# A change to a kernel

A Trainium2 kernel in raw Bass. Each change is traced through the code before it is run; then its result is given, and at the end why.

## The inputs

The reference program's inputs, by name, type and shape:

~~~text
r_user_features: int32 [512, 1]
r_candidate_features: int32 [512, 1]
r_recent_features: int32 [512, 50]
L0_rec_user_emb: float32 [12500, 128]
L0_rec_cand_emb: float32 [2500, 128]
L0_rec_recent_emb: float32 [50, 2500, 128]
L0_rec_gru_W_ih: float32 [384, 128]
L0_rec_gru_W_hh: float32 [384, 128]
L0_rec_gru_b_ih: float32 [384]
L0_rec_gru_b_hh: float32 [384]
L0_rec_att_W1: float32 [512, 32]
L0_rec_att_b1: float32 [32]
L0_rec_att_a1: float32 []
L0_rec_att_W2: float32 [32, 32]
L0_rec_att_b2: float32 [32]
L0_rec_att_a2: float32 []
L0_rec_att_W3: float32 [32, 1]
L0_rec_att_b3: float32 [1]
L0_rec_aug_Wr: float32 [256, 128]
L0_rec_aug_br: float32 [128]
L0_rec_aug_Wu: float32 [256, 128]
L0_rec_aug_bu: float32 [128]
L0_rec_aug_Wh: float32 [256, 128]
L0_rec_aug_bh: float32 [128]
L0_rec_dnn_W1: float32 [384, 128]
L0_rec_dnn_b1: float32 [128]
L0_rec_bn1_g: float32 [128]
L0_rec_bn1_b: float32 [128]
L0_rec_dnn_a1: float32 []
L0_rec_dnn_W2: float32 [128, 64]
L0_rec_dnn_b2: float32 [64]
L0_rec_bn2_g: float32 [64]
L0_rec_bn2_b: float32 [64]
L0_rec_dnn_a2: float32 []
L0_rec_dnn_W3: float32 [64, 1]
L0_rec_dnn_b3: float32 [1]
~~~

## The kernel

This version passes the check below. Parts that the changes do not touch are left out, as marked.

~~~python
import concourse.bass as bass
from concourse import mybir
from contextlib import ExitStack
B = 512
P = 128
NC = B // P
T = 50
CANDS = 2500
USERS = 12500
H2 = 64
A = 32
G = P // A
LAG = 5
FIRST = LAG + 1
RING = 8
AHEAD = 4
LOOPS = (T - FIRST - AHEAD) // RING
WHOLE = T - LAG
HALVES = (slice(0, B // 2), slice(B // 2, B))
EPS = 1e-5
(IH_R, IH_Z, IH_N, HH_R, HH_Z, HH_N, AUG_R, AUG_U, AUG_H, BN1_G, BN1_B, ATT_B1, ATT_B2,
 BN2_G, BN2_B, ATT_A1, ATT_A2, DNN_A1, DNN_A2, ATT_B3, DNN_B3, SMALL) = range(22)
(W_IR, W_IZ, W_IN, W_HR, W_HZ, W_HN, W_ARX, W_AUX, W_AHX, W_ARH, W_AUH, W_AHH,
 W_DU, W_DC, W_DH, WEIGHTS) = range(16)
SPLIT = W_AHH
INPUT = W_IN + 1
def recommender(nc, recent_idx, user_idx, cand_idx, user_emb, cand_emb, recent_emb,
# ... lines 28 to 31 left out
    ALU = mybir.AluOpType
    ACT = mybir.ActivationFunctionType
    with ExitStack() as ctx:
        def sb(name, shape, dt=fp32):
            return ctx.enter_context(nc.sbuf_tensor(name, shape, dt))
        def sem(name):
            return ctx.enter_context(nc.semaphore(name))
# ... lines 39 to 43 left out
        bias_z = sb("bias_z", [P, 1])
# ... lines 45 to 56 left out
        identity = sb("identity", [P, P])
# ... lines 58 to 66 left out
        fix_idx = sb("fix_idx", [P, 2, NC], i32)
        rows = sb("rows", [P, RING, NC, P])
        fix_rows = sb("fix_rows", [P, 2, NC, P])
        x_hi = sb("x_hi", [P, 2, B], fp32r)
        x_lo = sb("x_lo", [P, 2, B], fp32r)
        user_t = sb("user_t", [P, B])
        cand_t = sb("cand_t", [P, B])
# ... lines 74 to 81 left out
        zh = sb("zh", [P, B])
        zn = sb("zn", [P, B])
        hc = sb("hc", [P, G, B])
# ... lines 85 to 92 left out
        score_all = sb("score_all", [P, 2, G, B])
        score_dram = nc.dram_tensor("score_dram", [G, B], fp32, kind="Internal").ap()
# ... lines 95 to 97 left out
        ar = sb("ar", [P, B])
        au = sb("au", [P, B])
        su = sb("su", [P, B])
        rh = sb("rh", [P, B])
        hhat = sb("hhat", [P, B])
        keep = sb("keep", [P, B])
        take = sb("take", [P, B])
        dy = sb("dy", [P, B])
        dn = sb("dn", [P, B])
        stats = sb("stats", [P, 2, 6])
        aggr = sb("aggr", [P, 2])
        eps = sb("eps", [P, 1])
        pace = sb("pace", [P, 1])
        table_touch = sb("table_touch", [P, 1])
        std = sb("std", [P, 1])
        rstd = sb("rstd", [P, 1])
# ... lines 114 to 119 left out
        def bank(name):
            return ctx.enter_context(nc.psum_tensor(name, [P, B], fp32))
        ps_r, ps_z, ps_nx, ps_nh = bank("ps_r"), bank("ps_z"), bank("ps_nx"), bank("ps_nh")
        ps_x, ps_att, ps_au = bank("ps_x"), bank("ps_att"), bank("ps_au")
        ps_a = bank("ps_a")
# ... lines 125 to 129 left out
        idx_step, idx_ready, idx_copied = map(sem, ("idx_step", "idx_ready", "idx_copied"))
        gathered = [sem(f"gathered{s}") for s in range(RING)]
        fix_gathered = [sem("user_gathered"), sem("cand_gathered")]
        paced = sem("paced")
        aug_zeroed, table_loaded = map(sem, ("aug_zeroed", "table_loaded"))
        setup_step, w_ready, bias_ready, gru_zeroed = map(
            sem, ("setup_step", "w_ready", "bias_ready", "gru_zeroed"))
        fix_turned, fix_copied, cand_done, att_c_ready, att_w_ready = map(
            sem, ("fix_turned", "fix_copied", "cand_done", "att_c_ready", "att_w_ready"))
        x_turned, x_hi_ready, x_lo_ready = map(sem, ("x_turned", "x_hi_ready", "x_lo_ready"))
        nx_done, r_done, nh_done, z_done = map(sem, ("nx_done", "r_done", "nh_done", "z_done"))
        r_ready, z_ready, n_ready = map(sem, ("r_ready", "z_ready", "n_ready"))
        rhn_ready, n_pre_ready, zh_ready, zn_ready = map(sem, ("rhn_ready", "n_pre_ready", "zh_ready", "zn_ready"))
        h_ready, h_hi_ready, h_lo_ready, hc_ready = map(sem, ("h_ready", "h_hi_ready", "h_lo_ready", "hc_ready"))
        att1_done, att2_done, att3_done = map(sem, ("att1_done", "att2_done", "att3_done"))
# ... lines 145 to 147 left out
        spread = [sem(f"spread{j}") for j in range(G)]
        ar_done, au_done, ah_done = map(sem, ("ar_done", "au_done", "ah_done"))
        ar_ready, au_ready, hhat_ready = map(sem, ("ar_ready", "au_ready", "hhat_ready"))
        ah_hi_ready, ah_lo_ready = map(sem, ("ah_hi_ready", "ah_lo_ready"))
        rh_ready, su_ready, keep_ready, take_ready, ah_ready, constants_set = map(
            sem, ("rh_ready", "su_ready", "keep_ready", "take_ready", "ah_ready", "constants_set"))
# ... lines 154 to 156 left out
        def col(c, parts=P):
            return sm[0:parts, c:c + 1]
        def exists(i, k):
            return 0 <= RING * i + k < T if isinstance(i, int) else True
        def count(eng, semaphore, value):
            if not isinstance(value, int) or value > 0:
                eng.wait_ge(semaphore, value)
        def ends_group(i, k):
            return exists(i, k) and (k % G == G - 1 or (isinstance(i, int) and RING * i + k == T - 1))
        def scores_at_once(i, k):
            return ends_group(i, k - 1) and exists(i, k) and not opening(i, k)
        def scores_later(i, k):
            return ends_group(i, k - 2) and not scores_at_once(i, k - 1)
        def group(i, k):
            return (RING // G) * i + k // G
        def opening(i, k):
            return isinstance(i, int) and RING * i + k < LAG
        def pieces(gru):
            if gru:
                return ((slice(0, B), ps_a, ps_a),)
            return (HALVES[0], ps_a, ps_nh), (HALVES[1], ps_z, ps_nx)
        def aug_count(s, piece=1):
            if isinstance(s, int) and s >= WHOLE:
                return WHOLE + 2 * (s - WHOLE) + piece + 1
            return s + 1
        def run(eng, step):
            for k in range(FIRST):
                step(0, k)
            with eng.Fori(0, LOOPS) as i:
                for k in range(FIRST, FIRST + RING):
                    step(i, k)
            for k in range(FIRST, T + LAG - RING * LOOPS):
                step(LOOPS, k)
        LEFT, RIGHT = HALVES
# ... lines 191 to 193 left out
        def _(sp):
            sp.dma_start(idx_raw[:, 0:T, :], recent_idx).then_inc(idx_loaded, 16)
            sp.dma_start(fix_raw[:, 0, :], user_idx).then_inc(fix_idx_loaded, 16)
            sp.dma_start(fix_raw[:, 1, :], cand_idx).then_inc(fix_idx_loaded, 16)
            sp.dma_start(w[:, 0:INPUT, :], weights[:, 0:INPUT, :]).then_inc(input_w_loaded, 16)
            sp.dma_start(w[:, INPUT:SPLIT, :], weights[:, INPUT:SPLIT, :]).then_inc(w_loaded, 16)
            sp.dma_start(sm[:], small).then_inc(small_loaded, 16)
            sp.dma_start(w[:, SPLIT:WEIGHTS, :], weights[:, SPLIT:WEIGHTS, :]).then_inc(rest_w_loaded, 16)
            sp.dma_start(w1[:], att_w1).then_inc(att_loaded, 16)
            sp.dma_start(d2[:], dnn_w2).then_inc(dnn_loaded, 16)
            sp.dma_start(d3[:], dnn_w3).then_inc(dnn_loaded, 16)
            sp.dma_start(bias_rows[:], dnn_bias).then_inc(dnn_loaded, 16)
            sp.wait_ge(diag_cleared, 2)
            for j in range(G):
                block_j = slice(A * j, A * (j + 1))
                sp.dma_start(w2_diag[block_j, block_j], att_w2).then_inc(att_loaded, 16)
                sp.dma_start(w3_diag[block_j, j:j + 1], att_w3).then_inc(att_loaded, 16)
            for g in range(-(-T // G)):
                sp.wait_ge(score_ready, g + 1)
                for j in range(G):
                    count(sp, spread[j], 16 * g)
                sp.dma_start(score_dram, score[:]).then_inc(score_stored, 16)
                sp.wait_ge(score_stored, 16 * g + 16)
                count(sp, su_ready, G * g - G)
                for j in range(min(G, T - G * g)):
                    sp.dma_start(score_all[:, g % 2, j, :], score_dram[j:j + 1, :].broadcast_to([P, B]))\
                        .then_inc(spread[j], 16)
            sp.wait_ge(y_ready, 2)
            sp.dma_start(out, y[:]).then_inc(stored, 16)
            sp.wait_ge(stored, 16)
        @block.gpsimd
        def _(pool):
            nc.gpsimd.iota(idx_off[:], pattern=[[CANDS, T + 2], [0, NC]], base=0,
                           channel_multiplier=0).then_inc(offsets_made, 1)
            nc.gpsimd.memset(identity[:], 0.0).then_inc(identity_step, 1)
            pool.wait_ge(identity_step, 1)
            nc.gpsimd.affine_select(out=identity[:], in_=identity[:], compare_op=ALU.not_equal, fill=1.0,
                                    base=0, pattern=[[-1, P]], channel_multiplier=1).then_inc(identity_step, 1)
            def place_indices(i, k):
                half = (k // AHEAD) % 2
                if not (isinstance(i, int) and RING * i + k < 2 * AHEAD):
                    last = k - AHEAD - 1
                    pool.wait_ge(gathered[last % RING], 16 * NC * (i + last // RING + 1))
                nc.gpsimd.tensor_copy(idx_now[:, half], idx_all[:, bass.ds(RING * i + k, AHEAD), :])\
                    .then_inc(idx_copied, 1)
            def gather(i, k, chunks=range(NC)):
                for c in chunks:
                    nc.gpsimd.indirect_dma_start(
                        rows[:, k % RING, c, :], None, recent_emb,
                        bass.IndirectOffsetOnAxis(ap=idx_now[:, (k // AHEAD) % 2, k % AHEAD, c:c + 1], axis=0))\
                        .then_inc(gathered[k % RING], 16)
            def gather_fixed(f, table):
                for c in range(NC):
                    nc.gpsimd.indirect_dma_start(
                        fix_rows[:, f, c, :], None, table,
                        bass.IndirectOffsetOnAxis(ap=fix_idx[:, f, c:c + 1], axis=0)).then_inc(fix_gathered[f], 16)
            pool.wait_ge(idx_ready, 1)
            place_indices(0, 0)
            pool.wait_ge(idx_copied, 1)
            gather(0, 0)
            pool.wait_ge(idx_ready, 3)
            place_indices(0, AHEAD)
            pool.wait_ge(idx_copied, 2)
            for k in range(1, AHEAD):
                gather(0, k)
            gather_fixed(1, cand_emb)
            def step(i, k):
                t = RING * i + k
                if (k + 1) % AHEAD == 0 and exists(i, k + 1 + AHEAD):
                    place_indices(i, k + 1 + AHEAD)
                    pool.wait_ge(idx_copied, (RING // AHEAD) * i + (k + 1) // AHEAD + 2)
                if exists(i, k + AHEAD):
                    if not opening(i, k):
                        pool.wait_ge(h_ready, t)
                        count(pool, paced, t - LAG)
                        nc.gpsimd.tensor_tensor(pace[:], identity[:, 0:1], identity[:, 0:1], ALU.mult).then_inc(paced, 1)
                    elif k == AHEAD:
                        pool.wait_ge(h_ready, 1)
                    gather(i, k + AHEAD)
                if isinstance(i, int) and t == T - AHEAD:
                    gather_fixed(0, user_emb)
            run(pool, step)
        @block.scalar
        def _(act):
            def split_x(i, k):
                act.wait_ge(x_turned, RING * i + k + 1)
                nc.scalar.activation(x_hi[:, k % 2, :], ps_x[:], ACT.Copy).then_inc(x_hi_ready, 1)
            act.wait_ge(constants_set, 1)
            nc.scalar.activation(table_touch[:], eps[:], ACT.Sigmoid).then_inc(table_loaded, 1)
            act.wait_ge(table_loaded, 1)
            split_x(0, 0)
            act.wait_ge(small_loaded, 16)
            act.wait_ge(bias_ready, 4)
            def make_score(g):
                act.wait_ge(att3_done, g + 1)
                count(act, score_stored, 16 * g)
                nc.scalar.activation(score[:], ps_att[0:G, :], ACT.Sigmoid, bias=col(ATT_B3, G))\
                    .then_inc(score_ready, 1)
            def step(i, k):
                t = RING * i + k
                s = t - LAG
                gru, aug = exists(i, k), exists(i, k - LAG)
                if isinstance(i, int) and t == T:
                    act.wait_ge(fix_turned, 2)
                    nc.scalar.activation(user_t[:], ps_x[:], ACT.Copy).then_inc(fix_copied, 1)
                if not opening(i, k) and exists(i, k + 1):
                    split_x(i, k + 1)
                if gru:
                    act.wait_ge(r_done, t + 1)
                    nc.scalar.activation(r[:], ps_r[:], ACT.Sigmoid, bias=bias_r[:]).then_inc(r_ready, 1)
                    if exists(i, k - 1 - LAG):
                        act.wait_ge(ah_ready, s)
                        nc.scalar.activation(ah_hi[:], ah[:, (k - 1 - LAG) % 2, :], ACT.Copy).then_inc(ah_hi_ready, 1)
                if opening(i, k) and k == G - 1:
                    act.wait_ge(fix_turned, 1)
                    nc.scalar.activation(cand_t[:], ps_att[:], ACT.Copy).then_inc(fix_copied, 1)
                if scores_later(i, k):
                    make_score(group(i, k - 2))
                if gru:
                    act.wait_ge(z_done, t + 1)
                    nc.scalar.activation(z[:], ps_z[:], ACT.Sigmoid, bias=bias_z[:]).then_inc(z_ready, 1)
                if opening(i, k) and k == 0:
                    split_x(0, 1)
                if gru:
                    act.wait_ge(n_pre_ready, t + 1)
                    nc.scalar.activation(n[:], n_pre[:], ACT.Tanh, bias=col(IH_N)).then_inc(n_ready, 1)
                if opening(i, k) and k < LAG - 1:
                    split_x(i, k + 2)
                if aug:
                    for p, (cols, reset, _) in enumerate(pieces(gru)):
                        act.wait_ge(ar_done, aug_count(s, p))
                        nc.scalar.activation(ar[:, cols], reset[:, cols], ACT.Sigmoid, bias=col(AUG_R)).then_inc(ar_ready, 1)
                if aug:
                    act.wait_ge(au_done, s + 1)
                    nc.scalar.activation(au[:], ps_au[:], ACT.Sigmoid, bias=col(AUG_U)).then_inc(au_ready, 1)
                if gru:
                    act.wait_ge(h_ready, t + 1)
                    nc.scalar.activation(h_hi[:, k % RING, :], h[:, k % RING, :], ACT.Copy).then_inc(h_hi_ready, 1)
                if ends_group(i, k - 1):
                    act.wait_ge(att2_done, group(i, k - 1) + 1)
                    nc.scalar.activation(att_p2[:], ps_att[:], ACT.Relu, bias=col(ATT_B2)).then_inc(p2_ready, 1)
                    nc.scalar.activation(att_n2[:], ps_att[:], ACT.Relu, bias=att_nb2[:], scale=-1.0).then_inc(n2_ready, 1)
                if aug:
                    for p, (cols, _, candidate) in enumerate(pieces(gru)):
                        act.wait_ge(ah_done, aug_count(s, p))
                        nc.scalar.activation(hhat[:, cols], candidate[:, cols], ACT.Tanh, bias=col(AUG_H))\
                            .then_inc(hhat_ready, 1)
                if scores_at_once(i, k):
                    make_score(group(i, k - 1))
# ... lines 343 to 354 left out
        def _(dve):
# ... lines 356 to 362 left out
            def idx_op(ins):
                nonlocal steps
                steps += 1
                ins.then_inc(idx_step, 1)
                dve.wait_ge(idx_step, steps)
# ... lines 368 to 391 left out
            def split_x(i, k):
                dve.wait_ge(x_hi_ready, RING * i + k + 1)
                nc.vector.tensor_tensor(x_lo[:, k % 2, :], ps_x[:], x_hi[:, k % 2, :].bitcast(fp32),
                                        ALU.subtract).then_inc(x_lo_ready, 1)
# ... lines 396 to 405 left out
            split_x(0, 0)
            def product(i, k):
                dve.wait_ge(h_ready, RING * i + k + 1)
                nc.vector.tensor_tensor(hc[:, k % G, :], h[:, k % RING, :], cand_t[:], ALU.mult).then_inc(hc_ready, 1)
            def scale_rest():
                dve.wait_ge(dnn_loaded, 48)
                for f, a in enumerate((DNN_A1, DNN_A2)):
                    last = nc.vector.tensor_scalar(rest[:, f:f + 1], col(a), -1.0, 1.0, ALU.mult, ALU.add)
                last.then_inc(rest_made, 1)
                dve.wait_ge(rest_made, 1)
                nc.vector.tensor_scalar(d2_rest[:], d2[:], rest[:, 0:1], None, ALU.mult)
                nc.vector.tensor_scalar(d3_rest[:], d3[:], rest[0:H2, 1:2], None, ALU.mult).then_inc(rest_made, 1)
            def step(i, k):
# ... lines 419 to 421 left out
                slot = k % RING
                if isinstance(i, int) and t == T + 1:
                    scale_rest()
                if not opening(i, k) and exists(i, k + 1):
                    split_x(i, k + 1)
                if gru:
                    dve.wait_ge(nh_done, t + 1)
# ... lines 429 to 436 left out
                    dve.wait_ge(rhn_ready, t + 1)
                    nc.vector.tensor_tensor(n_pre[:], ps_nx[:], rhn[:], ALU.add).then_inc(n_pre_ready, 1)
                if opening(i, k) and k == 0:
                    split_x(0, 1)
                if gru:
                    dve.wait_ge(z_ready, t + 1)
                    nc.vector.tensor_tensor(zh[:], z[:], h[:, (k - 1) % RING, :], ALU.mult).then_inc(zh_ready, 1)
                    if opening(i, k) and k == G - 1:
                        dve.wait_ge(fix_copied, 1)
                        product(i, 0)
# ... lines 447 to 456 left out
                                                   op0=ALU.max, op1=ALU.add).then_inc(o1_ready, 1)
                if gru:
                    dve.wait_ge(n_ready, t + 1)
                    nc.vector.scalar_tensor_tensor(out=zn[:], in0=z[:], scalar=1.0, in1=n[:],
                                                   op0=ALU.subtract, op1=ALU.mult).then_inc(zn_ready, 1)
                if aug:
                    old = ah[:, (k - LAG - 1) % 2, :]
                    for p, (cols, _, _) in enumerate(pieces(gru)):
                        dve.wait_ge(ar_ready, aug_count(s, p))
                        count(dve, ah_ready, aug_count(s - 1))
                        nc.vector.tensor_tensor(rh[:, cols], ar[:, cols], old[:, cols], ALU.mult).then_inc(rh_ready, 1)
                if gru:
                    dve.wait_ge(zh_ready, t + 1)
                    dve.wait_ge(zn_ready, t + 1)
                    nc.vector.tensor_tensor(h[:, slot, :], zh[:], zn[:], ALU.subtract).then_inc(h_ready, 1)
                if gru and not opening(i, k):
                    if k % G == 0:
                        dve.wait_ge(att1_done, group(i, k))
                    product(i, k)
                if opening(i, k) and k < LAG - 1:
                    split_x(i, k + 2)
                if gru:
                    dve.wait_ge(h_ready, t + 1)
                    dve.wait_ge(h_hi_ready, t + 1)
                    nc.vector.tensor_tensor(h_lo[:, slot, :], h[:, slot, :], h_hi[:, slot, :].bitcast(fp32),
# ... lines 482 to 487 left out
                if ends_group(i, k - 1):
                    dve.wait_ge(p2_ready, g + 1)
                    dve.wait_ge(n2_ready, g + 1)
                    nc.vector.scalar_tensor_tensor(out=att_o2[:], in0=att_n2[:], scalar=att_na2[:], in1=att_p2[:],
                                                   op0=ALU.mult, op1=ALU.add).then_inc(o2_ready, 1)
                if aug:
                    new = ah[:, (k - LAG) % 2, :]
                    dve.wait_ge(spread[(k - LAG) % G], 16 * group(i, k - LAG) + 16)
                    dve.wait_ge(au_ready, s + 1)
                    nc.vector.tensor_tensor(su[:], au[:], score_all[:, ((k - LAG) // G) % 2, (k - LAG) % G, :],
                                            ALU.mult).then_inc(su_ready, 1)
                    for p, (cols, _, _) in enumerate(pieces(gru)):
                        dve.wait_ge(su_ready, s + 1)
                        nc.vector.scalar_tensor_tensor(out=keep[:, cols], in0=su[:, cols], scalar=1.0, in1=old[:, cols],
                                                       op0=ALU.subtract, op1=ALU.mult).then_inc(keep_ready, 1)
                    for p, (cols, _, _) in enumerate(pieces(gru)):
                        dve.wait_ge(hhat_ready, aug_count(s, p))
                        nc.vector.tensor_tensor(take[:, cols], su[:, cols], hhat[:, cols], ALU.mult).then_inc(take_ready, 1)
                    for p, (cols, _, _) in enumerate(pieces(gru)):
                        dve.wait_ge(keep_ready, aug_count(s, p))
                        dve.wait_ge(take_ready, aug_count(s, p))
                        nc.vector.tensor_tensor(new[:, cols], take[:, cols], keep[:, cols], ALU.subtract).then_inc(ah_ready, 1)
                if opening(i, k) and k >= G - 1:
                    if k % G == 0:
                        dve.wait_ge(att1_done, group(i, k))
                    product(i, k)
            run(dve, step)
# ... lines 515 to 542 left out
        def _(pe):
            mm = nc.tensor.matmul
            def turn(src, ps, semaphore):
                for c in range(NC):
                    last = nc.tensor.transpose(ps[:, c * P:(c + 1) * P], src[:, c, :], identity[:])
                last.then_inc(semaphore, 1)
            def turn_x(i, k):
                pe.wait_ge(gathered[k % RING], 16 * NC * (i + k // RING + 1))
                turn(rows[:, k % RING], ps_x, x_turned)
            def exact(ps, block_, hi, lo, start, stop, cols=slice(0, B)):
                mm(ps[:, cols], w_hi[:, block_, :], hi[:, cols], start=start, stop=False)
                mm(ps[:, cols], w_lo[:, block_, :], hi[:, cols], start=False, stop=False)
                return mm(ps[:, cols], w_hi[:, block_, :], lo[:, cols], start=False, stop=stop)
            def input_gate(i, k, ps, block_, read, closed):
                pe.wait_ge(x_lo_ready, RING * i + k + 1)
                count(pe, read, RING * i + k)
                return exact(ps, block_, x_hi[:, k % 2, :], x_lo[:, k % 2, :], True, closed)
# ... lines 560 to 566 left out
            pe.wait_ge(w_ready, 2)
            pe.wait_ge(x_lo_ready, 1)
            exact(ps_r, W_IR, x_hi[:, 0, :], x_lo[:, 0, :], False, True).then_inc(r_done, 1)
            exact(ps_z, W_IZ, x_hi[:, 0, :], x_lo[:, 0, :], False, True).then_inc(z_done, 1)
            exact(ps_nx, W_IN, x_hi[:, 0, :], x_lo[:, 0, :], True, True).then_inc(nx_done, 1)
            mm(ps_au[:], w[:, W_HN, :], h[:, RING - 1, :], start=True, stop=True)
            turn_x(0, 1)
            for _ in range(2):
                mm(ps_au[:], w[:, W_HN, :], h[:, RING - 1, :], start=True, stop=True)
            pe.wait_ge(att_w_ready, 1)
            pe.wait_ge(rest_w_loaded, 16)
            pe.wait_ge(aug_zeroed, 3)
            def attention_1(i, k):
                states = [(k - k % G + j) % RING for j in range(G)]
                tiles = [ps_att[A * j:A * (j + 1), :] for j in range(G)]
                count(pe, score_ready, group(i, k))
                pe.wait_ge(hc_ready, RING * i + k + 1)
                for tile, state in zip(tiles, states):
                    mm(tile, w1_hs[:], h[:, state, :], start=True, stop=False)
                for j, tile in enumerate(tiles):
                    last = mm(tile, w1[:, 3, :], hc[:, j, :], start=False, stop=True)
                last.then_inc(att1_done, 1)
            def attention_2(i, k):
                pe.wait_ge(o1_ready, group(i, k) + 1)
                mm(ps_att[:], w2_diag[:], att_o1[:], start=True, stop=True).then_inc(att2_done, 1)
            def attention_3(i, k):
                pe.wait_ge(o2_ready, group(i, k) + 1)
                mm(ps_att[0:G, :], w3_diag[:], att_o2[:], start=True, stop=True).then_inc(att3_done, 1)
# ... lines 595 to 618 left out
            def steady_step(i, k):
# ... lines 620 to 628 left out
                pe.wait_ge(rhn_ready, t)
                exact(ps_nh, W_HN, hi, lo, True, True).then_inc(nh_done, 1)
                if scores_later(i, k):
                    attention_3(i, k - 2)
                exact(ps_z, W_HZ, hi, lo, False, True).then_inc(z_done, 1)
                input_gate(i, k, ps_nx, W_IN, n_pre_ready, True).then_inc(nx_done, 1)
                if ends_group(i, k - 1):
                    attention_1(i, k - 1)
                count(pe, hhat_ready, s)
                exact(ps_a, W_ARX, state_hi, state_lo, True, False)
                count(pe, ah_hi_ready, s)
                mm(ps_a[:], w_hi[:, W_ARH, :], ah_hi[:], start=False, stop=False)
                mm(ps_a[:], w_lo[:, W_ARH, :], ah_hi[:], start=False, stop=False)
                count(pe, ah_lo_ready, s)
                mm(ps_a[:], w_hi[:, W_ARH, :], ah_lo[:], start=False, stop=True).then_inc(ar_done, 1)
                count(pe, au_ready, s)
                exact(ps_au, W_AUX, state_hi, state_lo, True, False)
                exact(ps_au, W_AUH, ah_hi[:], ah_lo[:], False, True).then_inc(au_done, 1)
                if ends_group(i, k - 1):
                    attention_2(i, k - 1)
                if exists(i, k + 1):
                    input_gate(i, k + 1, ps_r, W_IR, r_ready, False)
                pe.wait_ge(ar_ready, s + 1)
                exact(ps_a, W_AHX, state_hi, state_lo, True, False)
                pe.wait_ge(rh_ready, s + 1)
                mm(ps_a[:], w[:, W_AHH, :], rh[:], start=False, stop=True).then_inc(ah_done, 1)
                if exists(i, k + 1):
                    input_gate(i, k + 1, ps_z, W_IZ, z_ready, False)
                if exists(i, k + 2):
                    pe.wait_ge(x_lo_ready, t + 2)
                    turn_x(i, k + 2)
                if scores_at_once(i, k):
                    attention_3(i, k - 1)
            def closing_step(i, k):
                t = RING * i + k
                s = t - LAG
                halves = pieces(False)
                old = ah[:, (k - LAG - 1) % 2, :]
                state_hi, state_lo = h_hi[:, (k - LAG) % RING, :], h_lo[:, (k - LAG) % RING, :]
                if t == T:
                    pe.wait_ge(fix_gathered[0], 16 * NC)
                    turn(fix_rows[:, 0], ps_x, fix_turned)
                if t == T + 1:
                    pe.wait_ge(fix_copied, 2)
                    pe.wait_ge(dnn_loaded, 48)
                    pe.wait_ge(constants_set, 2)
                    for cols, ps in ((LEFT, ps_r), (RIGHT, ps_x)):
                        mm(ps[:, cols], bias_rows[:, 0:P], ones[:, cols], start=True, stop=False)
                        mm(ps[:, cols], w[:, W_DU, :], user_t[:, cols], start=False, stop=False)
                        mm(ps[:, cols], w[:, W_DC, :], cand_t[:, cols], start=False, stop=False)
                pe.wait_ge(au_ready, s)
                exact(ps_au, W_AUX, state_hi, state_lo, True, False)
                if scores_later(i, k):
                    attention_3(i, k - 2)
                pe.wait_ge(hhat_ready, WHOLE)
                pe.wait_ge(ar_ready, aug_count(s - 1))
                for cols, reset, _ in halves:
                    exact(reset, W_ARX, state_hi, state_lo, True, False, cols)
                if ends_group(i, k - 1):
# ... lines 688 to 701 left out
            def step(i, k):
                if opening(i, k):
                    opening_step(i, k)
                elif exists(i, k):
                    steady_step(i, k)
                else:
                    closing_step(i, k)
            run(pe, step)
            def keep_warm(times):
                for _ in range(times):
                    mm(ps_nh[:, LEFT], w[:, W_DH, :], cand_t[:, LEFT], start=True, stop=True)
# ... lines 713 to 735 left out
def kernel(**inputs):
# ... lines 737 to 740 left out
    def rows_of(a, n):
        return a.reshape(n, P, a.shape[1]).transpose(1, 0, 2)
    def chunks(idx):
        return np.ascontiguousarray(idx.reshape(NC, P, -1).transpose(1, 2, 0))
# ... lines 745 to 754 left out
    for c, a in ((IH_R, x["gru_b_ih"][0:P]), (IH_Z, x["gru_b_ih"][P:2 * P]), (IH_N, x["gru_b_ih"][2 * P:]),
# ... lines 756 to 758 left out
                 (ATT_B1, np.tile(x["att_b1"], G)), (ATT_B2, np.tile(x["att_b2"], G)),
# ... lines 760 to 782 left out
    aps = {name: nc.dram_tensor(name, a.shape, mybir.dt.from_np(a.dtype), kind="ExternalInput").ap()
           for name, a in arrays.items()}
    out = nc.dram_tensor("out", (1, B), mybir.dt.float32, kind="ExternalOutput").ap()
# ... lines 786 to 789 left out
~~~

## The check

Each version is built for the chip and then run in the instruction-level simulator with its race detector on. The run must end, and the outputs must be finite and agree with the reference within bounds. A version can fail by a data race, a semaphore race, a deadlock, NaN or inf, wrong values, a read of memory that it has not written, or a refusal by the build. The simulator fills memory that was never written with NaN and refuses most reads of bytes that still belong to an earlier tile.

## Change 1, to the kernel above

~~~diff
--- before.py
+++ after.py
@@ -16,6 +16,9 @@
 AHEAD = 4
 LOOPS = (T - FIRST - AHEAD) // RING
 WHOLE = T - LAG
+TURNED = LAG + 3
+SLOTS = 4
+SQUARE = 32
 HALVES = (slice(0, B // 2), slice(B // 2, B))
 EPS = 1e-5
 (IH_R, IH_Z, IH_N, HH_R, HH_Z, HH_N, AUG_R, AUG_U, AUG_H, BN1_G, BN1_B, ATT_B1, ATT_B2,
@@ -67,6 +70,9 @@
         fix_idx = sb("fix_idx", [P, 2, NC], i32)
         rows = sb("rows", [P, RING, NC, P])
         fix_rows = sb("fix_rows", [P, 2, NC, P])
+        x_dram = nc.dram_tensor("x_dram", [SLOTS, B, P], fp32, kind="Internal").ap()
+        x_square = sb("x_square", [P, SLOTS, B])
+        x_t = sb("x_t", [P, 2, B])
         x_hi = sb("x_hi", [P, 2, B], fp32r)
         x_lo = sb("x_lo", [P, 2, B], fp32r)
         user_t = sb("user_t", [P, B])
@@ -107,7 +113,6 @@
         stats = sb("stats", [P, 2, 6])
         aggr = sb("aggr", [P, 2])
         eps = sb("eps", [P, 1])
-        pace = sb("pace", [P, 1])
         table_touch = sb("table_touch", [P, 1])
         std = sb("std", [P, 1])
         rstd = sb("rstd", [P, 1])
@@ -130,7 +135,8 @@
         idx_step, idx_ready, idx_copied = map(sem, ("idx_step", "idx_ready", "idx_copied"))
         gathered = [sem(f"gathered{s}") for s in range(RING)]
         fix_gathered = [sem("user_gathered"), sem("cand_gathered")]
-        paced = sem("paced")
+        x_stored = sem("x_stored")
+        x_squared = [sem(f"x_squared{j}") for j in range(SLOTS)]
         aug_zeroed, table_loaded = map(sem, ("aug_zeroed", "table_loaded"))
         setup_step, w_ready, bias_ready, gru_zeroed = map(
             sem, ("setup_step", "w_ready", "bias_ready", "gru_zeroed"))
@@ -171,6 +177,12 @@
             return (RING // G) * i + k // G
         def opening(i, k):
             return isinstance(i, int) and RING * i + k < LAG
+        def starts_group(i, k):
+            return k % G == 0
+        def by_pe(i, k):
+            return isinstance(i, int) and RING * i + k < TURNED
+        def homed(i, k):
+            return exists(i, k) and not (isinstance(i, int) and RING * i + k == T - 1)
         def pieces(gru):
             if gru:
                 return ((slice(0, B), ps_a, ps_a),)
@@ -208,7 +220,7 @@
                 block_j = slice(A * j, A * (j + 1))
                 sp.dma_start(w2_diag[block_j, block_j], att_w2).then_inc(att_loaded, 16)
                 sp.dma_start(w3_diag[block_j, j:j + 1], att_w3).then_inc(att_loaded, 16)
-            for g in range(-(-T // G)):
+            def spread_scores(g):
                 sp.wait_ge(score_ready, g + 1)
                 for j in range(G):
                     count(sp, spread[j], 16 * g)
@@ -218,6 +230,22 @@
                 for j in range(min(G, T - G * g)):
                     sp.dma_start(score_all[:, g % 2, j, :], score_dram[j:j + 1, :].broadcast_to([P, B]))\
                         .then_inc(spread[j], 16)
+            def square_x(t):
+                slot = t % SLOTS
+                sp.wait_ge(gathered[t % RING], 16 * NC * (t // RING + 1))
+                if t >= TURNED + SLOTS:
+                    sp.wait_ge(x_turned, t - SLOTS + 1)
+                sp.dma_start(x_dram[slot].rearrange("(c p) d -> p c d", p=P), rows[:, t % RING]).then_inc(x_stored, 16)
+                sp.wait_ge(x_stored, 16 * (t - TURNED + 1))
+                source = x_dram[slot].rearrange("(c b) (i d) -> i b c d", b=SQUARE, d=SQUARE)
+                for j in range(P // SQUARE):
+                    sp.dma_start(x_square[SQUARE * j:SQUARE * (j + 1), slot, :].rearrange("b (c d) -> b c d", d=SQUARE),
+                                 source[j]).then_inc(x_squared[slot], 16)
+            for t in range(TURNED - AHEAD, T + LAG):
+                if t % G == 0:
+                    spread_scores(t // G - 1)
+                if TURNED <= t + AHEAD < T:
+                    square_x(t + AHEAD)
             sp.wait_ge(y_ready, 2)
             sp.dma_start(out, y[:]).then_inc(stored, 16)
             sp.wait_ge(stored, 16)
@@ -257,27 +285,41 @@
             for k in range(1, AHEAD):
                 gather(0, k)
             gather_fixed(1, cand_emb)
+            def split_x(i, k):
+                pool.wait_ge(x_hi_ready, RING * i + k + 1)
+                nc.gpsimd.tensor_tensor(x_lo[:, k % 2, :], x_t[:, k % 2, :], x_hi[:, k % 2, :].bitcast(fp32),
+                                        ALU.subtract).then_inc(x_lo_ready, 1)
+            def product(i, k):
+                if k % G == 0:
+                    pool.wait_ge(att1_done, group(i, k))
+                pool.wait_ge(h_ready, RING * i + k + 1)
+                nc.gpsimd.tensor_tensor(hc[:, k % G, :], h[:, k % RING, :], cand_t[:], ALU.mult).then_inc(hc_ready, 1)
             def step(i, k):
                 t = RING * i + k
                 if (k + 1) % AHEAD == 0 and exists(i, k + 1 + AHEAD):
                     place_indices(i, k + 1 + AHEAD)
                     pool.wait_ge(idx_copied, (RING // AHEAD) * i + (k + 1) // AHEAD + 2)
                 if exists(i, k + AHEAD):
-                    if not opening(i, k):
-                        pool.wait_ge(h_ready, t)
-                        count(pool, paced, t - LAG)
-                        nc.gpsimd.tensor_tensor(pace[:], identity[:, 0:1], identity[:, 0:1], ALU.mult).then_inc(paced, 1)
-                    elif k == AHEAD:
+                    if opening(i, k) and k == AHEAD:
                         pool.wait_ge(h_ready, 1)
-                    gather(i, k + AHEAD)
+                    gather(i, k + AHEAD, range(0, 2))
+                if exists(i, k - 1) and not opening(i, k - 1):
+                    product(i, k - 1)
+                if exists(i, k + AHEAD):
+                    gather(i, k + AHEAD, range(2, 3))
+                if exists(i, k + 1) and not by_pe(i, k + 1):
+                    split_x(i, k + 1)
+                if exists(i, k + AHEAD):
+                    gather(i, k + AHEAD, range(3, NC))
                 if isinstance(i, int) and t == T - AHEAD:
                     gather_fixed(0, user_emb)
             run(pool, step)
         @block.scalar
         def _(act):
             def split_x(i, k):
+                source = ps_x[:] if by_pe(i, k) else x_t[:, k % 2, :]
                 act.wait_ge(x_turned, RING * i + k + 1)
-                nc.scalar.activation(x_hi[:, k % 2, :], ps_x[:], ACT.Copy).then_inc(x_hi_ready, 1)
+                nc.scalar.activation(x_hi[:, k % 2, :], source, ACT.Copy).then_inc(x_hi_ready, 1)
             act.wait_ge(constants_set, 1)
             nc.scalar.activation(table_touch[:], eps[:], ACT.Sigmoid).then_inc(table_loaded, 1)
             act.wait_ge(table_loaded, 1)
@@ -296,14 +338,14 @@
                 if isinstance(i, int) and t == T:
                     act.wait_ge(fix_turned, 2)
                     nc.scalar.activation(user_t[:], ps_x[:], ACT.Copy).then_inc(fix_copied, 1)
-                if not opening(i, k) and exists(i, k + 1):
-                    split_x(i, k + 1)
                 if gru:
                     act.wait_ge(r_done, t + 1)
                     nc.scalar.activation(r[:], ps_r[:], ACT.Sigmoid, bias=bias_r[:]).then_inc(r_ready, 1)
                     if exists(i, k - 1 - LAG):
                         act.wait_ge(ah_ready, s)
                         nc.scalar.activation(ah_hi[:], ah[:, (k - 1 - LAG) % 2, :], ACT.Copy).then_inc(ah_hi_ready, 1)
+                if not opening(i, k) and exists(i, k + 1):
+                    split_x(i, k + 1)
                 if opening(i, k) and k == G - 1:
                     act.wait_ge(fix_turned, 1)
                     nc.scalar.activation(cand_t[:], ps_att[:], ACT.Copy).then_inc(fix_copied, 1)
@@ -311,7 +353,8 @@
                     make_score(group(i, k - 2))
                 if gru:
                     act.wait_ge(z_done, t + 1)
-                    nc.scalar.activation(z[:], ps_z[:], ACT.Sigmoid, bias=bias_z[:]).then_inc(z_ready, 1)
+                    gate = z if opening(i, k) else ps_z
+                    nc.scalar.activation(gate[:], ps_z[:], ACT.Sigmoid, bias=bias_z[:]).then_inc(z_ready, 1)
                 if opening(i, k) and k == 0:
                     split_x(0, 1)
                 if gru:
@@ -322,10 +365,12 @@
                 if aug:
                     for p, (cols, reset, _) in enumerate(pieces(gru)):
                         act.wait_ge(ar_done, aug_count(s, p))
-                        nc.scalar.activation(ar[:, cols], reset[:, cols], ACT.Sigmoid, bias=col(AUG_R)).then_inc(ar_ready, 1)
+                        gate = reset if gru else ar
+                        nc.scalar.activation(gate[:, cols], reset[:, cols], ACT.Sigmoid, bias=col(AUG_R)).then_inc(ar_ready, 1)
                 if aug:
                     act.wait_ge(au_done, s + 1)
-                    nc.scalar.activation(au[:], ps_au[:], ACT.Sigmoid, bias=col(AUG_U)).then_inc(au_ready, 1)
+                    gate = ps_au if homed(i, k) else au
+                    nc.scalar.activation(gate[:], ps_au[:], ACT.Sigmoid, bias=col(AUG_U)).then_inc(au_ready, 1)
                 if gru:
                     act.wait_ge(h_ready, t + 1)
                     nc.scalar.activation(h_hi[:, k % RING, :], h[:, k % RING, :], ACT.Copy).then_inc(h_hi_ready, 1)
@@ -336,7 +381,7 @@
                 if aug:
                     for p, (cols, _, candidate) in enumerate(pieces(gru)):
                         act.wait_ge(ah_done, aug_count(s, p))
-                        nc.scalar.activation(hhat[:, cols], candidate[:, cols], ACT.Tanh, bias=col(AUG_H))\
+                        nc.scalar.activation(hhat[:, cols], (ps_x if gru else candidate)[:, cols], ACT.Tanh, bias=col(AUG_H))\
                             .then_inc(hhat_ready, 1)
                 if scores_at_once(i, k):
                     make_score(group(i, k - 1))
@@ -407,6 +452,16 @@
             def product(i, k):
                 dve.wait_ge(h_ready, RING * i + k + 1)
                 nc.vector.tensor_tensor(hc[:, k % G, :], h[:, k % RING, :], cand_t[:], ALU.mult).then_inc(hc_ready, 1)
+            def turn_x(i, k):
+                dve.wait_ge(x_squared[k % SLOTS], 16 * (P // SQUARE) * ((RING // SLOTS) * i + k // SLOTS
+                                                                       - (TURNED + SLOTS - 1 - k % SLOTS) // SLOTS + 1))
+                nc.vector.transpose(x_t[:, k % 2, :], x_square[:, k % SLOTS, :]).then_inc(x_turned, 1)
+            def scale(i, k):
+                gate, scaled = (ps_au, ps_au) if homed(i, k) else (au, su)
+                dve.wait_ge(spread[(k - LAG) % G], 16 * group(i, k - LAG) + 16)
+                dve.wait_ge(au_ready, RING * i + k - LAG + 1)
+                nc.vector.tensor_tensor(scaled[:], gate[:], score_all[:, ((k - LAG) // G) % 2, (k - LAG) % G, :],
+                                        ALU.mult).then_inc(su_ready, 1)
             def scale_rest():
                 dve.wait_ge(dnn_loaded, 48)
                 for f, a in enumerate((DNN_A1, DNN_A2)):
@@ -422,7 +477,7 @@
                 slot = k % RING
                 if isinstance(i, int) and t == T + 1:
                     scale_rest()
-                if not opening(i, k) and exists(i, k + 1):
+                if not opening(i, k) and exists(i, k + 1) and by_pe(i, k + 1):
                     split_x(i, k + 1)
                 if gru:
                     dve.wait_ge(nh_done, t + 1)
@@ -440,7 +495,8 @@
                     split_x(0, 1)
                 if gru:
                     dve.wait_ge(z_ready, t + 1)
-                    nc.vector.tensor_tensor(zh[:], z[:], h[:, (k - 1) % RING, :], ALU.mult).then_inc(zh_ready, 1)
+                    gate = z if opening(i, k) else ps_z
+                    nc.vector.tensor_tensor(zh[:], gate[:], h[:, (k - 1) % RING, :], ALU.mult).then_inc(zh_ready, 1)
                     if opening(i, k) and k == G - 1:
                         dve.wait_ge(fix_copied, 1)
                         product(i, 0)
@@ -457,22 +513,24 @@
                                                    op0=ALU.max, op1=ALU.add).then_inc(o1_ready, 1)
                 if gru:
                     dve.wait_ge(n_ready, t + 1)
-                    nc.vector.scalar_tensor_tensor(out=zn[:], in0=z[:], scalar=1.0, in1=n[:],
+                    gate, share = (z, zn) if opening(i, k) else (ps_z, ps_z)
+                    if not opening(i, k):
+                        dve.wait_ge(zh_ready, t + 1)
+                    nc.vector.scalar_tensor_tensor(out=share[:], in0=gate[:], scalar=1.0, in1=n[:],
                                                    op0=ALU.subtract, op1=ALU.mult).then_inc(zn_ready, 1)
                 if aug:
                     old = ah[:, (k - LAG - 1) % 2, :]
                     for p, (cols, _, _) in enumerate(pieces(gru)):
                         dve.wait_ge(ar_ready, aug_count(s, p))
                         count(dve, ah_ready, aug_count(s - 1))
-                        nc.vector.tensor_tensor(rh[:, cols], ar[:, cols], old[:, cols], ALU.mult).then_inc(rh_ready, 1)
+                        gate = ps_a if gru else ar
+                        nc.vector.tensor_tensor(rh[:, cols], gate[:, cols], old[:, cols], ALU.mult).then_inc(rh_ready, 1)
                 if gru:
                     dve.wait_ge(zh_ready, t + 1)
                     dve.wait_ge(zn_ready, t + 1)
-                    nc.vector.tensor_tensor(h[:, slot, :], zh[:], zn[:], ALU.subtract).then_inc(h_ready, 1)
-                if gru and not opening(i, k):
-                    if k % G == 0:
-                        dve.wait_ge(att1_done, group(i, k))
-                    product(i, k)
+                    nc.vector.tensor_tensor(h[:, slot, :], zh[:], share[:], ALU.subtract).then_inc(h_ready, 1)
+                if gru and aug and not starts_group(i, k - LAG):
+                    scale(i, k)
                 if opening(i, k) and k < LAG - 1:
                     split_x(i, k + 2)
                 if gru:
@@ -492,21 +550,23 @@
                                                    op0=ALU.mult, op1=ALU.add).then_inc(o2_ready, 1)
                 if aug:
                     new = ah[:, (k - LAG) % 2, :]
-                    dve.wait_ge(spread[(k - LAG) % G], 16 * group(i, k - LAG) + 16)
-                    dve.wait_ge(au_ready, s + 1)
-                    nc.vector.tensor_tensor(su[:], au[:], score_all[:, ((k - LAG) // G) % 2, (k - LAG) % G, :],
-                                            ALU.mult).then_inc(su_ready, 1)
+                    if not gru or starts_group(i, k - LAG):
+                        scale(i, k)
+                    scaled, taken = (ps_au, ps_au) if homed(i, k) else (su, take)
                     for p, (cols, _, _) in enumerate(pieces(gru)):
                         dve.wait_ge(su_ready, s + 1)
-                        nc.vector.scalar_tensor_tensor(out=keep[:, cols], in0=su[:, cols], scalar=1.0, in1=old[:, cols],
+                        nc.vector.scalar_tensor_tensor(out=keep[:, cols], in0=scaled[:, cols], scalar=1.0, in1=old[:, cols],
                                                        op0=ALU.subtract, op1=ALU.mult).then_inc(keep_ready, 1)
+                    if exists(i, k + 2) and not by_pe(i, k + 2):
+                        turn_x(i, k + 2)
                     for p, (cols, _, _) in enumerate(pieces(gru)):
                         dve.wait_ge(hhat_ready, aug_count(s, p))
-                        nc.vector.tensor_tensor(take[:, cols], su[:, cols], hhat[:, cols], ALU.mult).then_inc(take_ready, 1)
+                        dve.wait_ge(keep_ready, aug_count(s, p))
+                        nc.vector.tensor_tensor(taken[:, cols], scaled[:, cols], hhat[:, cols], ALU.mult).then_inc(take_ready, 1)
                     for p, (cols, _, _) in enumerate(pieces(gru)):
                         dve.wait_ge(keep_ready, aug_count(s, p))
                         dve.wait_ge(take_ready, aug_count(s, p))
-                        nc.vector.tensor_tensor(new[:, cols], take[:, cols], keep[:, cols], ALU.subtract).then_inc(ah_ready, 1)
+                        nc.vector.tensor_tensor(new[:, cols], taken[:, cols], keep[:, cols], ALU.subtract).then_inc(ah_ready, 1)
                 if opening(i, k) and k >= G - 1:
                     if k % G == 0:
                         dve.wait_ge(att1_done, group(i, k))
@@ -569,10 +629,7 @@
             exact(ps_r, W_IR, x_hi[:, 0, :], x_lo[:, 0, :], False, True).then_inc(r_done, 1)
             exact(ps_z, W_IZ, x_hi[:, 0, :], x_lo[:, 0, :], False, True).then_inc(z_done, 1)
             exact(ps_nx, W_IN, x_hi[:, 0, :], x_lo[:, 0, :], True, True).then_inc(nx_done, 1)
-            mm(ps_au[:], w[:, W_HN, :], h[:, RING - 1, :], start=True, stop=True)
             turn_x(0, 1)
-            for _ in range(2):
-                mm(ps_au[:], w[:, W_HN, :], h[:, RING - 1, :], start=True, stop=True)
             pe.wait_ge(att_w_ready, 1)
             pe.wait_ge(rest_w_loaded, 16)
             pe.wait_ge(aug_zeroed, 3)
@@ -630,32 +687,33 @@
                 exact(ps_nh, W_HN, hi, lo, True, True).then_inc(nh_done, 1)
                 if scores_later(i, k):
                     attention_3(i, k - 2)
+                input_gate(i, k, ps_nx, W_IN, n_pre_ready, True).then_inc(nx_done, 1)
                 exact(ps_z, W_HZ, hi, lo, False, True).then_inc(z_done, 1)
-                input_gate(i, k, ps_nx, W_IN, n_pre_ready, True).then_inc(nx_done, 1)
                 if ends_group(i, k - 1):
                     attention_1(i, k - 1)
-                count(pe, hhat_ready, s)
+                count(pe, rh_ready, s)
                 exact(ps_a, W_ARX, state_hi, state_lo, True, False)
                 count(pe, ah_hi_ready, s)
                 mm(ps_a[:], w_hi[:, W_ARH, :], ah_hi[:], start=False, stop=False)
                 mm(ps_a[:], w_lo[:, W_ARH, :], ah_hi[:], start=False, stop=False)
                 count(pe, ah_lo_ready, s)
                 mm(ps_a[:], w_hi[:, W_ARH, :], ah_lo[:], start=False, stop=True).then_inc(ar_done, 1)
-                count(pe, au_ready, s)
+                count(pe, ah_ready, s)
                 exact(ps_au, W_AUX, state_hi, state_lo, True, False)
                 exact(ps_au, W_AUH, ah_hi[:], ah_lo[:], False, True).then_inc(au_done, 1)
                 if ends_group(i, k - 1):
                     attention_2(i, k - 1)
                 if exists(i, k + 1):
                     input_gate(i, k + 1, ps_r, W_IR, r_ready, False)
-                pe.wait_ge(ar_ready, s + 1)
-                exact(ps_a, W_AHX, state_hi, state_lo, True, False)
+                count(pe, hhat_ready, s)
+                exact(ps_x, W_AHX, state_hi, state_lo, True, False)
                 pe.wait_ge(rh_ready, s + 1)
-                mm(ps_a[:], w[:, W_AHH, :], rh[:], start=False, stop=True).then_inc(ah_done, 1)
+                mm(ps_x[:], w[:, W_AHH, :], rh[:], start=False, stop=True).then_inc(ah_done, 1)
                 if exists(i, k + 1):
+                    pe.wait_ge(h_ready, t + 1)
                     input_gate(i, k + 1, ps_z, W_IZ, z_ready, False)
-                if exists(i, k + 2):
-                    pe.wait_ge(x_lo_ready, t + 2)
+                if by_pe(i, k + 2):
+                    pe.wait_ge(hhat_ready, s + 1)
                     turn_x(i, k + 2)
                 if scores_at_once(i, k):
                     attention_3(i, k - 1)
@@ -665,9 +723,6 @@
                 halves = pieces(False)
                 old = ah[:, (k - LAG - 1) % 2, :]
                 state_hi, state_lo = h_hi[:, (k - LAG) % RING, :], h_lo[:, (k - LAG) % RING, :]
-                if t == T:
-                    pe.wait_ge(fix_gathered[0], 16 * NC)
-                    turn(fix_rows[:, 0], ps_x, fix_turned)
                 if t == T + 1:
                     pe.wait_ge(fix_copied, 2)
                     pe.wait_ge(dnn_loaded, 48)
@@ -681,6 +736,11 @@
                 if scores_later(i, k):
                     attention_3(i, k - 2)
                 pe.wait_ge(hhat_ready, WHOLE)
+                if t == T:
+                    pe.wait_ge(fix_gathered[0], 16 * NC)
+                    turn(fix_rows[:, 0], ps_x, fix_turned)
+                    pe.wait_ge(h_ready, T)
+                    pe.wait_ge(rh_ready, WHOLE)
                 pe.wait_ge(ar_ready, aug_count(s - 1))
                 for cols, reset, _ in halves:
                     exact(reset, W_ARX, state_hi, state_lo, True, False, cols)
~~~

### Trace

1. Hunks in order.
- Constants `TURNED = LAG + 3` = 8, `SLOTS = 4`, `SQUARE = 32`. `FIRST = LAG + 1` = 6 is not touched.
- New `x_dram`, `x_square` [128, 4, 512], `x_t` [128, 2, 512]. `pace` and `paced` go; `x_stored` and `x_squared[0..3]` come.
- New helpers `starts_group`, `by_pe`, `homed`.
- SP: the score loop becomes `spread_scores`, interleaved with `square_x`.
- Pool: `split_x` and `product` are added; the gather is cut into chunks 0-1, 2 and 3; the `h_ready` and `paced` waits before it go.
- ACT: the `split_x` source depends on `by_pe`; gates are written in place in ps_z, ps_a, ps_au; hhat is read from ps_x.
- DVE: `turn_x` and `scale` are added, with in-place PSUM operands; splits by DVE remain only under `by_pe`.
- PE: warm-up matmuls go, W_AHX/W_AHH move to ps_x, waits change, and `turn_x` runs only under `by_pe`. The user transpose moves later in `closing_step`.

2. Space. x_square is 4*512*4 = 8 KiB per partition and x_t is 4 KiB, against a `pace` of 4 bytes. The whole total cannot be formed because several buffer declarations are left out.

3. SP, first trips. `range(TURNED - AHEAD, T + LAG)` is 4..54. At t = 4 it runs `spread_scores(0)`, then `square_x(8)`: gathered[0] >= 16*4*2 = 128, slot 0, x_stored >= 16. Four block DMAs raise x_squared[0] to 64. At t = 8: `spread_scores(1)`, `square_x(12)`, which waits x_turned >= 12-4+1 = 9, the turn of x 8. The last group is g = 52/4-1 = 12, and 50 steps make 13 groups. Counts agree.

4. DVE `turn_x` wait. For i = 0, k = 8: 64*(0 + 2 - (11-0)//4 + 1) = 64*(2-2+1) = 64. For k = 9: 64*(2 - 10//4 + 1) = 64. For k = 12: 64*(3-2+1) = 128. These match the SP increments. The transpose works on 32x32 blocks, as the Trainium skill's VectorE page states, and `source[j]` places block (c, j) so that its transpose lands at partitions 32j. The layout is consistent.

5. Is the gather into rows safe without `h_ready`? At step t it overwrites the slot of x t-4. In the loop, Pool waited `x_hi_ready` in the previous step's `split_x`; ACT had waited `x_turned` for that x. For x from 8 on, that turn waited x_squared, issued after `sp.wait_ge(x_stored, ...)`; for earlier x the PE transposes themselves raise x_turned. The old rows have been read. This closes on those waits.

6. ps_x at step 5. PE writes `exact(ps_x, W_AHX, ...)`; s = 0 so `hhat_ready` gives no wait. Could DVE still be reading ps_x for x 6? Just before, `input_gate(i, k + 1, ps_r, ...)` waits x_lo_ready >= 7, which is DVE's subtraction of x 6. Afterwards `turn_x` of x 7 waits hhat_ready >= 1, so ACT has read ps_x. No overlap.

7. Who turns x 7? In `run`, steps k = 0..5 have i = 0 as an integer; from k = 6 the body stands inside `eng.Fori(0, LOOPS) as i`. At step 5 PE evaluates `by_pe(i, k + 2)` = by_pe(0, 7): integer, 7 < 8, true. PE therefore transposes x 7 into ps_x and raises x_turned to 8. DVE at step 5 has `not by_pe(i, k + 2)` false, so it does not turn x 7. SP begins at x 8.

8. Who splits x 7, and from where? The split of x k+1 is made in step k, so x 7 belongs to step 6, the first one in the loop. There `by_pe(i, 7)` begins `isinstance(i, int) and`. Is the loop variable an integer? The helper `exists` has `if isinstance(i, int) else True`, a branch meant for the loop value, and `opening` relies on the same test. So by_pe is False.
ACT takes `source = ps_x[:] if by_pe(i, k) else x_t[:, k % 2, :]`, which is x_t[:, 1, :]. Its wait x_turned >= 8 is met by the PE turn. Pool splits as well, from x_t[:, 1, :], while DVE skips its split. The counts stay complete, so nothing stops, but the data are in ps_x.

9. Has anything written x_t[:, 1, :] by then? The only writer is `nc.vector.transpose(x_t[:, k % 2, :], ...)`. Its first call is at step 6 with k+2 = 8, slot 0. Slot 1 is first written at step 7 for x 9. `x_t` is a name created by this change, so unchanged left-out lines cannot fill it. ACT's Copy at step 6 of the first trip reads 512 columns never written, filled with NaN.

10. Could the read race with DVE's turn of x 9? DVE reaches that turn in step 7, after `n_pre_ready` for t = 7 needed ps_nx. That product needed `x_lo_ready` >= 8, Pool's split, itself after `x_hi_ready` >= 8. The read and the later write are ordered, so the unwritten read is no race.

11. Semaphore x_turned has two producers. DVE's first turn (x 8) is at step 6, after its `nx_done` and keep work. In step 6 PE's W_IN `input_gate` needs x 6 only, but step 5's hhat wait precedes PE's turn of 7. Is PE's eighth increment before DVE's ninth? DVE waits `au_ready` for s = 1, whose PE matmuls follow the turn of 7 on PE, where matmuls complete in program order. The order holds.

12. In-place gates. ps_z is overwritten by sigmoid, read by DVE for zh, then `share` after `zh_ready`; PE's next W_IZ waits `h_ready` t+1. ps_au is rewritten only after `count(pe, ah_ready, s)`. ps_a is rewritten after `rh_ready`. VectorE has one PSUM input in each of these operations, and fp32 PSUM writes are legal. Pool touches only SBUF: x_t, x_hi, x_lo, h, cand_t, hc.

13. Hand-over of the products. DVE makes h 0..4 in the opening; Pool's first is k-1 = 5 in step 6. No product is missed. `closing_step` and `opening_step` are partly left out and no verdict rests on them.

14. Weighing. The certain fault is step 9: x 7 is turned into ps_x by the peeled step, and split from unwritten x_t by the loop body. It holds on every schedule and occurs at loop trip 0. The earlier accesses traced are ordered. The fault is a read of unwritten bytes, and NaN is what such bytes hold. The forecast is NaN met at ACT's split of x 7, with the never-written read the close second name for the same event.

Verdict before the run: it produces NaN or inf (chance of passing: 4 in 100).

### Result

The version failed with a data race.

~~~text
RaceCondition: Single-core race (core 0)
WRITE(rows) without proper synchronization with prior op READ(rows) which is PE instruction #30, but this WRITE is only synchronized with PE instructions through #20. The current op is SDMA packets on SWDGE queue 0 (qPoolDynamic) engines 0,1,2,3,4,5,6,7,8,9,10,11,12,13,14,15 (#44 on engine 0).
Prior Instruction I-2303 :  PE Matmult wait:S[gathered2]>=64 out=[dt.float32@ps_x_set:[[512, 128], [1, 128]]] in=[dt.float32@identity_set:[[128, 128], [1, 128]], dt.float32@rows_set+1024:[[4096, 128], [1, 128]]] start_tensor_calc=True stop_tensor_calc=True is_transpose=True tile_size=(128, 128) tile_position=(0, 0) 
Current Instruction I-712 :  PL DMACopy out=[dt.float32@rows_set+1024:[[4096, 128], [1, 128]]] in=[dt.float32@recent_emb_set:[[128, 125000], [1, 128]], dt.int32@idx_now_set+8:[[32, 128], [1, 1]], R[Pool_last_index_710]] queue=qPoolDynamic mode=Copy oob_is_err=True cce_op=AluOpType.bypass single_packet=False ant_dge_precooked=False  update:S[gathered2]+=16
~~~

## Trying a fix

Offset 1024 is slot 2, chunk 0. Pool's copy I-712 gathers x 10 there in step 6, while PE #30, the first transpose of x 2, may still read. Pool is synchronized only through PE #20, from `h_ready` >= 1 in step 4. Trace step 5 credited the previous step's `split_x`, but step 5 skips it: `by_pe(0, 6)` holds. `product` in step 6 comes after chunks 0-1. The removed `h_ready` wait set this off. Pool needs h 2 finished before step 6; a wait in peeled step 5 supplies that without a wait on every trip. From step 7, `product` and `split_x` order the gathers. Trace step 9's unwritten x_t also stands: `TURNED` must be `FIRST + 1`, so that x 7, split in the loop, is turned by DVE.

~~~diff
--- before.py
+++ after.py
@@ -17,5 +17,5 @@
 LOOPS = (T - FIRST - AHEAD) // RING
 WHOLE = T - LAG
-TURNED = LAG + 3
+TURNED = FIRST + 1
 SLOTS = 4
 SQUARE = 32
@@ -303,4 +303,6 @@
                     if opening(i, k) and k == AHEAD:
                         pool.wait_ge(h_ready, 1)
+                    elif isinstance(i, int) and t == LAG:
+                        pool.wait_ge(h_ready, FIRST - AHEAD + 1)
                     gather(i, k + AHEAD, range(0, 2))
                 if exists(i, k - 1) and not opening(i, k - 1):
~~~

The new wait is for 3, so h 2 and therefore PE's turn of x 2 precede the gather of x 10. With TURNED 7, SP squares x 7 at t = 3, x_squared[3] reaches 64 and DVE turns it in step 5; its wait is 64*(1 - 10//4 + 2 - 1) for slot 0 and likewise 64 for slot 3. PE's steady turn falls away. The main risk is another ordering fault hidden behind this race, especially in left-out lines. Chance of passing: 66 in 100.

The patched version passed the check.

The run confirms both edits together: race gone, outputs within bounds, though not run on a chip. Neither was tested alone. The patch cures the race. "Pool needs h 2 finished" is too strict: Pool needs only x 2's rows read, and `h_ready` 3 implies that. The forecast's "64*(1 - 10//4 + 2 - 1)" is 0; for x 8 the code gives 64*(2 - 10//4 + 1) = 64. Given up is PE's turn of x 7, leaving its `steady_step` branch dead.

## Why change 1 failed

By the Trainium skill, engines run in parallel and are ordered only by semaphores. Before the change `pool.wait_ge(h_ready, t)` demanded 6 at this gather, so h 0 to h 5 existed and x 2 had been read. A chip could transpose x 10's rows as x 2; how often is not run. The fault of trace steps 7 to 9 is separate: a loop value fails `isinstance(i, int)`, so `by_pe` is false for x 7 in the first loop step.

The trace in hindsight. Step 5 went wrong: "In the loop, Pool waited `x_hi_ready` in the previous step's `split_x`". The first loop step has a peeled step before it, in which Pool skips the split. That the PE transposes "raise x_turned" is true, but before this gather Pool has met no wait, direct or through another engine, that implies the increment for x 2. Listing the waits in Pool's `step` from k = 0 to the first gather of k = 6 would have shown only `h_ready` 1, `gathered[3]` and Pool's own `idx_copied`. Step 14's claim that the traced accesses are ordered falls with it.

Steps 7 to 9 remain sound from the printed lines: PE turns x 7 into ps_x, while the loop body splits it from unwritten `x_t`. That was not run, since the race stopped the simulator. The patched version lacks this second fault: `by_pe(0, 7)` is now false in step 5, so DVE fills `x_t` slot 1 before the loop body splits it.

To carry over. When a change drops a wait before a gather into a ring and leans on waits inside new work, list the waits the issuing engine has really met at the first reuse of each slot, including steps where the new work is skipped or stands after the gather.
